# A change to a kernel

A Trainium2 kernel in raw Bass. Each change is traced through the code before it is run; then its result is given, and at the end why.

## The inputs

From the reference program:

~~~python
kernel_name = 'mk_lm_tower_d2_tok_ids512_r4_52d6c5'
~~~

The reference program's inputs, by name, type and shape:

~~~text
x: int32 [4, 1024]
mask_BS_i1_0: int32 [4, 1024]
L0_tok_tok_emb: float32 [8000, 128]
L0_tok_pos_emb: float32 [1024, 128]
L0_tok_Wq: float32 [2, 128, 128]
L0_tok_Wk: float32 [2, 128, 128]
L0_tok_Wv: float32 [2, 128, 128]
L0_tok_Wo: float32 [2, 128, 128]
L0_tok_bo: float32 [2, 128]
L0_tok_ln1_g: float32 [2, 128]
L0_tok_ln1_b: float32 [2, 128]
L0_tok_ln2_g: float32 [2, 128]
L0_tok_ln2_b: float32 [2, 128]
L0_tok_W1: float32 [2, 128, 512]
L0_tok_b1: float32 [2, 512]
L0_tok_W2: float32 [2, 512, 128]
L0_tok_b2: float32 [2, 128]
L0_attn_gamma: float32 [128]
L0_attn_beta: float32 [128]
L0_attn_w_xyz: float32 [128, 384]
L0_attn_b_xyz: float32 [384]
L0_attn_w_end: float32 [128, 128]
L0_attn_b_end: float32 [128]
L0_ffn_Wr: float32 [8, 128]
L0_ffn_W1: float32 [8, 512, 128]
L0_ffn_W2: float32 [8, 128, 512]
L1_attn_Wq: float32 [128, 128]
L1_attn_Wk: float32 [128, 64]
L1_attn_Wv: float32 [128, 64]
L1_ffn_gate_w: float32 [128, 16]
L1_ffn_gate_b: float32 [16]
L1_ffn_shared_w1: float32 [128, 192]
L1_ffn_shared_b1: float32 [192]
L1_ffn_shared_w2: float32 [96, 128]
L1_ffn_shared_b2: float32 [128]
L1_ffn_shared_act: float32 [5]
L1_ffn_expert_w1: float32 [16, 128, 192]
L1_ffn_expert_b1: float32 [16, 192]
L1_ffn_expert_w2: float32 [16, 96, 128]
L1_ffn_expert_b2: float32 [16, 128]
L1_ffn_expert_act: float32 [16, 5]
~~~

## The kernel

This version passes the check below. Parts that the changes do not touch are left out, as marked.

~~~python
from contextlib import ExitStack
import numpy as np
import concourse.bass as bass
from concourse import mybir
F32 = mybir.dt.float32
BF16 = mybir.dt.bfloat16
F32R = mybir.dt.float32r
I32 = mybir.dt.int32
ALU = mybir.AluOpType
ACT = mybir.ActivationFunctionType
AX_X = mybir.AxisListType.X
P = 128
B, T = 4, 1024
N = B * T
CH = 512
NCH = N // CH
# ... lines 17 to 23 left out
E1 = 16
# ... lines 25 to 39 left out
Z_ROWS = 4 * HD
# ... lines 41 to 52 left out
    before = dict(calls=0, mx=0, red=0, sc=0, items=0, qk=0, chain=0, init=0, oev=0, stores=0, z=0, rest_v=0, rest_p=0, rest_n=0)
# ... lines 54 to 91 left out
def at(n, step=1):
    return (n + CREDIT) * step
def build(nc, A):
    with ExitStack() as ctx:
# ... lines 96 to 100 left out
        def sems(prefix, names, dma=()):
            made = {}
            for n in list(names) + list(dma):
                made[n] = sem(f"{prefix}_{n}")
                credited.append((made[n], 16 if n in dma else 1))
            return made
# ... lines 107 to 113 left out
        g1_scr = scratch("g1_scr", (N // P, E1, P))
        xT = sb("xT", [P, N])
        hT = sb("hT", [P, N])
        ident = sb("ident", [P, P])
# ... lines 118 to 144 left out
        work = sb("work", [P, WORK])
        def area():
            used = [0]
            def take(shape, dt=F32, parts=P):
                n = int(np.prod(shape))
                words = n if dt in (F32, I32) else (n + 1) // 2
                v = work[0:parts, used[0]:used[0] + words]
                used[0] += words
                assert used[0] <= WORK, used[0]
                if dt != F32:
                    v = v.bitcast(dt)
                if len(shape) == 2:
                    v = v.rearrange("p (a b) -> p a b", a=shape[0])
                if len(shape) == 3:
                    v = v.rearrange("p (a b c) -> p a b c", a=shape[0], b=shape[1])
                return v
            return take
        bank = ctx.enter_context(nc.psum_tensor("bank", [P, 8, CH], F32))
# ... lines 163 to 168 left out
        s_settled = sem("settled")
# ... lines 170 to 173 left out
        def settled(eng):
            eng.sem_inc(s_settled, 1)
        def phase_end(eng, name, l=0):
# ... lines 177 to 190 left out
        take = area()
# ... lines 192 to 218 left out
            def body(b, p):
                settled(pool)
                pool.tensor_copy(em_cur[p], em_idx[:, bass.ds(b * TB, TB)]).then_inc(EM["cur"], 1)
                pool.wait_ge(EM["cur"], at(b + 1))
                settled(pool)
                for t in range(TB):
                    g, n = t % 4, b * TB + t
                    pool.wait_ge(EM["posed"], at(n + 1 - 4))
                    settled(pool)
                    pool.indirect_dma_start(out=em_row[g], out_offset=None, in_=A["tok"],
                                            in_offset=bass.IndirectOffsetOnAxis(ap=em_cur[p][:, t:t + 1], axis=0),
                                            ).then_inc(gathered[g], 16)
# ... lines 231 to 234 left out
            def body(b, p):
                for t in range(TB):
                    g, n = t % 4, b * TB + t
                    pe.wait_ge(EM["posed"], at(n + 1))
                    pe.wait_ge(EM["copied"], at(n + 1 - 4))
                    pe.transpose(bank[:, g, 0:P], em_sum[g], ident[:, :]).then_inc(EM["turned"], 1)
# ... lines 241 to 263 left out
            def body(b, p):
                for t in range(TB):
                    g, n = t % 4, b * TB + t
                    v.wait_ge(gathered[g], (b * (TB // 4) + t // 4 + 1) * 16)
                    v.wait_ge(EM["turned"], at(n + 1 - 4))
                    v.tensor_tensor(em_sum[g], em_row[g], em_pos[:, t, :], ALU.add).then_inc(EM["posed"], 1)
            em_batches(v, body)
        def em_act(act):
            def body(b, p):
                for t in range(TB):
                    g, n = t % 4, b * TB + t
                    act.wait_ge(EM["turned"], at(n + 1))
                    act.activation(xT[:, bass.ds(n * P, P)], bank[:, g, 0:P], ACT.Copy).then_inc(EM["copied"], 1)
            em_batches(act, body)
        take = area()
# ... lines 279 to 304 left out
        def ln_dve(v, S, base, src, gained=False):
            def norm(c):
# ... lines 307 to 309 left out
                v.tensor_tensor(out, ln_n[:, c, :], ln_t[:, c, :], ALU.mult).then_inc(S["norm"], 1)
            for c in range(NCH):
                v.wait_ge(S["mean"], at(base + c + 1))
                v.tensor_tensor(ln_c[:, c, :], src[:, c * CH:(c + 1) * CH], bank[:, c % 4, :],
                                ALU.subtract).then_inc(S["cent"], 1)
            for c in range(NCH):
                v.wait_ge(S["rstd"], at(base + c + 1))
                v.scalar_tensor_tensor(out=ln_t[:, c, :], in0=bank[:, 4 + c % 4, :], scalar=EPS,
                                       in1=ln_r[:, c, :], op0=ALU.add, op1=ALU.mult).then_inc(S["vr"], 1)
                v.tensor_tensor(ln_n[:, c, :], ln_c[:, c, :], ln_r[:, c, :], ALU.mult).then_inc(S["raw"], 1)
# ... lines 320 to 322 left out
        def ln_act(act, S, base, gain, weights=None):
# ... lines 324 to 377 left out
        def wait_stored(eng, S, l, g, i, p):
            eng.wait_ge(S[f"stored{p}"], at(g["before"]["stores"] + (l * (B // 2) + i) * g["stores"], 16))
        def qkv_pool(pool, S, l, g):
            R = QB[g["mode"]]
            def prepare(i, p):
# ... lines 383 to 392 left out
                pool.tensor_copy(R["h"][:, p, 0:g["pad"]],
                                 hT[:, bass.ds(b * T, 1)].broadcast_to([P, g["pad"]])).then_inc(S["h"], 1)
# ... lines 395 to 397 left out
            def body(i, p, more):
                if more:
                    prepare(i + p, 1 - p)
                for n, (kind, c, w) in enumerate(qkv_items(g)[:n_qk(g)]):
                    parts = R["qp" if kind == "q" else "kp"][p]
                    c0 = c + (g["pad"] if kind == "k" else 0)
                    pool.wait_ge(S["two"], at(g["before"]["qk"] + (l * B + 2 * i + p) * n_qk(g) + n + 1))
                    pool.tensor_tensor(parts[:, 2, c0:c0 + w], R["f"][:, n % 3, 0:w], parts[:, 1, c0:c0 + w],
                                       ALU.subtract).then_inc(S["q"], 1)
            prepare(0, 0)
            pairs(pool, body)
        def qkv_pe(pe, S, l, g, wq, wk, wv, wq2=None, wk2=None, bv=None):
            R = QB[g["mode"]]
            items = qkv_items(g)
            def body(i, p, more):
                b = 2 * i + p
                for n, (kind, c, w) in enumerate(items):
# ... lines 415 to 419 left out
                    if kind == "v":
                        for t in range(4):
                            hs = R["h"][:, p, (c + t) * g["qt"]:(c + t) * g["qt"] + P]
                            last = pe.matmul(bank[:, s, t * P:(t + 1) * P], hs, wv,
                                             start=True, stop=bv is None)
                            if bv is not None:
                                last = pe.matmul(bank[:, s, t * P:(t + 1) * P], ones_row[:, :], bv,
                                                 start=False, stop=True)
                    else:
                        x = hT[:, bass.ds(b * T + c, w)]
                        last = pe.matmul(bank[:, s, 0:w], wq if kind == "q" else wk, x,
                                         start=True, stop=True)
                        if wq2 is not None:
                            last = pe.matmul(bank[:, s + 1, 0:w], wq2 if kind == "q" else wk2,
                                             x, start=True, stop=True)
                    last.then_inc(S["mm"], 1)
# ... lines 436 to 438 left out
        def qkv_act(act, S, l, g, bq=0.0, bk=0.0):
            R = QB[g["mode"]]
            items = qkv_items(g)
            def body(i, p, more):
                b = 2 * i + p
                for n, (kind, c, w) in enumerate(items):
                    s = n % 3
                    m = g["before"]["items"] + (l * B + b) * len(items) + n
                    act.wait_ge(S["mm"], at(m + 1))
                    if kind == "v":
                        if c == 0:
                            wait_stored(act, S, l, g, i, p)
                        act.activation(R["v"][p][:, :, c:c + 4, :],
                                       bank[:, 2 * s, :].rearrange("p (t h d) -> p h t d", t=4, h=H),
                                       ACT.Copy).then_inc(S["evac"], 1)
                    else:
                        act.wait_ge(S["q"], at(g["before"]["qk"] + (l * B + b) * n_qk(g) + (n + 1 - 3 if n >= 3 else 0)))
                        last = act.activation(R["f"][:, s, 0:w], bank[:, 2 * s, 0:w], ACT.Identity,
                                              bias=bq if kind == "q" else bk)
                        if g["mode"] == "causal":
                            last = act.activation(R["f2"][:, s, 0:w], bank[:, 2 * s + 1, 0:w], ACT.Copy)
                        last.then_inc(S["evac"], 1)
# ... lines 461 to 498 left out
        def qkv_sp(sp, S, l, g):
            R = QB[g["mode"]]
            items = qkv_items(g)
            if g["mode"] == "causal":
                sp.dma_start(R["cos"], A["cos"].rearrange("a p t -> p a t")).then_inc(S["rope"], 16)
                sp.dma_start(R["sin"], A["sin"].rearrange("a p t -> p a t")).then_inc(S["rope"], 16)
# ... lines 505 to 507 left out
            def body(i, p, more):
                b = 2 * i + p
                n, stored = l * B + b, S[f"stored{p}"]
                sp.wait_ge(S["q"], at(g["before"]["qk"] + n * n_qk(g) + len(g["q_chunks"])))
                for j, part in enumerate(Q_PARTS):
                    sp.dma_start(q_stack[bass.ds(b * H, H), j * HD:(j + 1) * HD, 0:g["nq"]],
                                 R["qp"][p][:, part, 0:g["nq"]]).then_inc(stored, 16)
                sp.wait_ge(S["q"], at(g["before"]["qk"] + (n + 1) * n_qk(g)))
                for j, part in enumerate(K_PARTS):
                    sp.dma_start(k_stack[bass.ds(b * H, H), j * HD:(j + 1) * HD, 0:g["nk"]],
                                 R["kp"][p][:, part, 0:g["nk"]]).then_inc(stored, 16)
                sp.wait_ge(S["evac"], at(g["before"]["items"] + (n + 1) * len(items)))
                sp.dma_start(v_scr[bass.ds(b, 1), :, :, 0:g["nt"] * HD].rearrange("b h p x -> p (b h) x"),
                             R["v"][p][:, :, 0:g["nt"], :].rearrange("p h t d -> p h (t d)")).then_inc(stored, 16)
# ... lines 522 to 524 left out
        def first(g, l):
# ... lines 526 to 578 left out
        def make_rest(eng, S, l, g, i, j, t):
# ... lines 580 to 583 left out
            eng.wait_ge(S["exp"], at(m + 1))
            eng.wait_ge(S["pv"], at(m + 1 - 4))
            eng.tensor_tensor(R["rest"][t % 4][:, lo:T], R["p"][t % 4][:, lo:T], R["high"][t % 4][:, lo:T],
                              ALU.subtract).then_inc(S[name], 1)
        def attn_sp(sp, S, l, g):
            R = AB[g["mode"]]
            def load(i, j, start=False):
                u, s = g["slots"] * i + j, slot_sem(S, "load", j)
                rows = g["score_rows"]
# ... lines 593 to 596 left out
                sp.dma_start(R["q"][0:STACK, j, :],
                             q_stack[bass.ds(u, 1), :, 0:g["nq"]].rearrange("u r t -> (u r) t")).then_inc(s, 16)
                sp.dma_start(R["k"][0:rows, j, :],
                             k_stack[bass.ds(u, 1), 0:rows, 0:g["nk"]].rearrange("u r t -> (u r) t")).then_inc(s, 16)
                sp.dma_start(R["vc"][:, j, :, :].rearrange("p t d -> p (t d)"),
                             v_flat[bass.ds(u, 1), :, 0:g["nt"] * HD].rearrange("u p x -> (u p) x")).then_inc(s, 16)
            def row(i, j):
                s = slot_sem(S, "row", j)
                sp.wait_ge(S["split"], at(first(g, l) + g["slots"] * i + j + 1))
# ... lines 606 to 608 left out
            def store(i, j):
                u, s = g["slots"] * i + j, slot_sem(S, "z", j)
                sp.wait_ge(S["oev"], at(g["before"]["oev"] + (l * U + u + 1) * g["evacs"]))
                for x in g["z_parts"]:
# ... lines 613 to 616 left out
                    else:
                        sp.dma_start(z_scr[x][bass.ds(u, 1), :, :].rearrange("u d t -> (u d) t"), z).then_inc(s, 16)
            def body(i, j, ahead, more):
                if ahead and not g["late"]:
                    row(i + (j + 2) // g["slots"], (j + 2) % g["slots"])
                if more and g["late"]:
                    row(i + (j + 1) // g["slots"], (j + 1) % g["slots"])
                store(i, j)
# ... lines 625 to 640 left out
        def attn_pool(pool, S, l, g):
# ... lines 642 to 675 left out
            def split(i, j):
# ... lines 677 to 689 left out
                pool.tensor_tensor(part[2], rest, part[1], ALU.subtract).then_inc(S["split"], 1)
            def body(i, j, ahead, more):
                for t in range(g["steps"]):
                    if g["rest"][t] == "p":
                        make_rest(pool, S, l, g, i, j, t)
                    if more and t == 1 and g["late"]:
                        split(i + (j + 1) // g["slots"], (j + 1) % g["slots"])
                    if ahead and t == (0 if g["mode"] == "window" else 5):
                        values(i + (j + 2) // g["slots"], (j + 2) % g["slots"])
# ... lines 699 to 703 left out
        def attn_pe(pe, S, l, g):
# ... lines 705 to 709 left out
            def max_step(i, j, s):
# ... lines 711 to 715 left out
                if g["mode"] == "window":
                    pe.matmul(o[0:g["qt"], :], identb[0:g["qt"], 0:g["qt"]], band_q[0:g["qt"], :, :],
                              start=True, stop=False, skip_group_check=True)
                    for x in range(4):
                        c = (t + x) * g["qt"]
                        last = pe.matmul(o[0:g["qt"], x * P:(x + 1) * P], R["q"][0:sr, j, c:c + g["qt"]],
                                         R["k"][0:sr, j, c:c + P], start=False, stop=(x == 3),
                                         skip_group_check=True)
                else:
                    diagonal = g["mode"] == "causal" and k0 + w == (t + 1) * P
                    last = pe.matmul(o[:, 0:w], R["q"][0:sr, j, t * P:(t + 1) * P], R["k"][0:sr, j, k0:k0 + w],
                                     start=True, stop=True)
                    if diagonal:
                        last = pe.matmul(o[:, w - P:w], identb[:, :], causal_q[:, :], start=False, stop=True,
                                         skip_group_check=True)
                last.then_inc(S["mx"], 1)
            def turn_max(i, j):
# ... lines 733 to 735 left out
                pe.transpose(bank[0:g["nt"], (j * NS + NS - 1) % 2, 0:g["qt"]], R["m"][0:g["qt"], j % 4, 0:g["nt"]],
                             ident[0:g["qt"], 0:g["qt"]]).then_inc(S["mt"], 1)
            def score_step(i, j, t):
# ... lines 739 to 742 left out
                if g["mode"] == "window":
                    o = bank[:, 2 + t, 0:4 * g["qt"]]
                    pe.matmul(o, identb[:, :], band_k[:, :, :], start=True, stop=False, skip_group_check=True)
                    for x in range(4):
                        c = (4 * t + x) * g["qt"]
                        last = pe.matmul(o[:, x * g["qt"]:(x + 1) * g["qt"]], R["k"][0:er, j, c:c + P],
                                         R["q"][0:er, j, c:c + g["qt"]], start=False, stop=(x == 3),
                                         skip_group_check=True)
                else:
                    lo = t * P if g["mode"] == "causal" else 0
                    for half in range(2):
# ... lines 754 to 758 left out
                        last = pe.matmul(o[:, c0 - half * CH:CH], R["k"][0:er, j, t * P:(t + 1) * P],
                                         R["q"][0:er, j, c0:c1], start=True, stop=True)
                        if diagonal:
                            last = pe.matmul(o[:, c0 - half * CH:c0 - half * CH + P], identb[:, :],
                                             causal_k[:, :], start=False, stop=True, skip_group_check=True)
                last.then_inc(S["sc"], 1)
            def value_step(i, j, t):
# ... lines 766 to 773 left out
                if g["mode"] == "window":
                    for x in range(4):
                        last = pe.matmul(bank[0:Z_ROWS, 5 + t, x * g["qt"]:(x + 1) * g["qt"]],
                                         R["vf"][:, j % 4, 4 * t + x, :], R["p"][t][:, x * g["qt"]:(x + 1) * g["qt"]],
                                         start=True, stop=True)
                    last.then_inc(S["pv"], 1)
# ... lines 780 to 788 left out
                for half, c0, c1 in halves:
                    last = pe.matmul(bank[0:Z_ROWS, 6 + half, c0 - half * CH:CH], R["vr"][:, j % 4, t, :],
                                     R["rest"][t % 4][:, c0:c1], start=False,
                                     stop=(g["mode"] == "causal" or t == g["steps"] - 1), skip_group_check=True)
                last.then_inc(S["pv"], 1)
            def body(i, j, ahead, more):
                i2, j2 = i + (j + 2) // g["slots"], (j + 2) % g["slots"]
                for t in range(g["steps"]):
                    now = max_slice(g, t) if ahead else []
                    if more and t == 0 and g["late"]:
                        turn_max(i + (j + 1) // g["slots"], (j + 1) % g["slots"])
                    for x in range(3):
                        for s in now[x:x + 1]:
                            max_step(i2, j2, s)
                        if x == 0 and (more or t + g["ahead"] < g["steps"]):
                            score_step(*following(i, j, t, g["ahead"], g["steps"], g["slots"]))
                        if x == 1:
                            value_step(i, j, t)
                    if ahead and t == g["turn"] and not g["late"]:
                        turn_max(i2, j2)
# ... lines 809 to 855 left out
            def body(i, j, ahead, more):
                for t in range(g["steps"]):
                    if more or t + g["ahead"] < g["steps"]:
                        exp(*following(i, j, t, g["ahead"], g["steps"], g["slots"]))
                    if g["mode"] == "window" or t == g["steps"] - 1:
                        sums(i, j, t)
# ... lines 862 to 864 left out
        def attn_dve(v, S, l, g):
# ... lines 866 to 887 left out
            def split(i, j):
# ... lines 889 to 892 left out
                if g["late"]:
                    v.tensor_scalar(rest, mt, -1.0, None, ALU.mult).then_inc(S["red"], 1)
                    return
                part = [R["ap"][0:g["nt"], j % 4, x, 0:g["qt"]] for x in range(3)]
                v.tensor_scalar(part[0], mt, -1.0, None, ALU.mult).then_inc(S["chain"], 1)
                v.wait_ge(S["chain"], at(3 * u + 1))
                v.scalar_tensor_tensor(out=rest, in0=mt, scalar=-1.0, in1=part[0], op0=ALU.mult,
                                       op1=ALU.subtract).then_inc(S["red"], 1)
# ... lines 901 to 903 left out
                v.tensor_tensor(part[2], rest, part[1], ALU.subtract).then_inc(S["chain"], 1)
# ... lines 905 to 909 left out
            def body(i, j, ahead, more):
                i2, j2 = i + (j + 2) // g["slots"], (j + 2) % g["slots"]
                for t in range(g["steps"]):
                    now = max_slice(g, t) if ahead else []
                    if more and t == 0 and g["late"]:
                        split(i + (j + 1) // g["slots"], (j + 1) % g["slots"])
                    for s in now[0:1]:
                        maximum(i2, j2, s)
                    if more or t + 2 < g["steps"]:
                        rest_of(*following(i, j, t, 2, g["steps"], g["slots"]))
                    for s in now[1:]:
                        maximum(i2, j2, s)
                    if ahead and t == g["turn"] and not g["late"]:
                        split(i2, j2)
# ... lines 924 to 932 left out
        take = area()
# ... lines 934 to 946 left out
        def out_sp(sp, S, l, scramble=False, parts=True):
            for c in range(NCH):
# ... lines 949 to 951 left out
                for buf, src in ((ou_d, z_scr[3]), (ou_n, z_scr[0]), (ou_n1, z_scr[1]), (ou_n2, z_scr[2]))[
                        0:4 if parts else 2]:
                    if scramble:
                        rows = scrambled(src).rearrange("u s h r -> u (s h) r").rearrange(
# ... lines 956 to 961 left out
        def out_act(act, S, l, parts=True):
# ... lines 963 to 972 left out
        def out_pool(pool, S, l, parts=True):
            for c in range(NCH):
                n, g = l * NCH + c, c % OR
                if parts:
                    pool.wait_ge(*out_in(S, l, c, parts))
                    pool.tensor_tensor(ou_n[:, g, :], ou_n[:, g, :], ou_n1[:, g, :], ALU.add).then_inc(S["n1"], 1)
# ... lines 979 to 981 left out
                pool.tensor_tensor(ou_t[:, g, :], ou_d[:, g, :], ou_r[:, g, :], ALU.mult).then_inc(S["dr"], 1)
# ... lines 983 to 986 left out
        def out_dve(v, S, l, bias, project=True, parts=True):
            def raw(c):
                n, g = l * NCH + c, c % OR
                if parts:
                    v.wait_ge(S["n1"], at(n + 1 - LAYERS * NCH))
                    v.tensor_tensor(ou_n[:, g, :], ou_n[:, g, :], ou_n2[:, g, :], ALU.add).then_inc(S["n2"], 1)
# ... lines 993 to 996 left out
                v.tensor_tensor(ou_z[:, g, :], ou_n[:, g, :], ou_r[:, g, :], ALU.mult).then_inc(S["raw"], 1)
            def z(c):
# ... lines 999 to 1001 left out
                v.tensor_tensor(ou_z[:, g, :], ou_z[:, g, :], ou_t[:, g, :], ALU.mult).then_inc(S["z"], 1)
            def add(c):
                n, g = l * NCH + c, c % OR
                x = xT[:, c * CH:(c + 1) * CH]
                if project:
                    v.wait_ge(S["mm"], at(n + 1))
                    v.scalar_tensor_tensor(out=x, in0=bank[:, g, :], scalar=bias, in1=x, op0=ALU.add,
                                           op1=ALU.add).then_inc(S["x"], 1)
                else:
                    v.wait_ge(S["z"], at(n + 1))
                    v.tensor_tensor(x, x, ou_z[:, g, :], ALU.add).then_inc(S["mm"], 1)
# ... lines 1013 to 1026 left out
        take = area()
        ff_r = take([2, FB, CH])
        FF_NAMES = ["up", "act", "down", "x"]
        def ffn_pe(pe, S, l):
# ... lines 1031 to 1035 left out
            def down(c, g):
                pe.wait_ge(S["x"], at(l * NCH + c + 1 - 2))
                for k in range(FB):
                    pe.wait_ge(S["act"], at((l * NCH + c) * FB + k + 1))
                    last = pe.matmul(bank[:, 4 + g, :], w_tok2[:, k, :], ff_r[:, g, k, :],
                                     start=(k == 0), stop=(k == FB - 1))
                last.then_inc(S["down"], 1)
# ... lines 1043 to 1051 left out
        def ffn_act(act, S, l):
            with act.Fori(0, NCH // 2) as i:
                for g in range(2):
                    c = l * NCH + 2 * i + g
                    act.wait_ge(S["down"], at(c + 1 - 2))
# ... lines 1057 to 1060 left out
        def ffn_dve(v, S, l):
            with v.Fori(0, NCH // 2) as i:
                for g in range(2):
                    v.wait_ge(S["down"], at(l * NCH + 2 * i + g + 1))
                    x = xT[:, bass.ds((2 * i + g) * CH, CH)]
                    v.scalar_tensor_tensor(out=x, in0=bank[:, 4 + g, :], scalar=vec_tok[:, 5:6], in1=x,
                                           op0=ALU.add, op1=ALU.add).then_inc(S["x"], 1)
        NT_ = N // P
        take = area()
# ... lines 1070 to 1077 left out
        def gate_pe(pe, S, E, wr):
            with pe.Fori(0, NCH // 2) as i:
                for g in range(2):
# ... lines 1081 to 1087 left out
                    for t in range(4):
                        last = pe.transpose(bank[:, 2 + g, t * E:(t + 1) * E], ga_l[0:E, g, t * P:(t + 1) * P],
                                            ident[0:E, 0:E])
                    last.then_inc(S["turn"], 1)
            pe.wait_ge(S["gates"], at(1))
            for x in range(NT_ * E // P):
                last = pe.transpose(bank[:, 4, x * P:(x + 1) * P], ga_buf[5][:, x * P:(x + 1) * P], ident[:, :])
            last.then_inc(S["rows"], 1)
# ... lines 1096 to 1105 left out
        def gate_dve(v, S, E):
            lt, key, order, first, second, w = gate_views(E)
# ... lines 1108 to 1114 left out
            def pick(one, source, top):
                link(v.tensor_reduce(top, source, AX_X, ALU.max))
                link(v.tensor_tensor(key, source, wide(top), ALU.is_equal))
                link(v.tensor_tensor(key, key, order, ALU.mult))
# ... lines 1119 to 1122 left out
            with v.Fori(0, NCH // 2) as i:
                for g in range(2):
                    n = 2 * i + g
                    v.wait_ge(S["turn"], at(n + 1))
                    v.tensor_copy(ga_buf[0][:, bass.ds(n * 4 * E, 4 * E)], bank[:, 2 + g, 0:4 * E]
                                  ).then_inc(S["tok"], 1)
            v.wait_ge(S["tok"], at(NCH))
            pick(first, lt, ga_m[0])
            link(v.tensor_scalar(w, first, -1.0, 1.0, ALU.mult, ALU.add))
            link(v.tensor_tensor(w, w, lt, ALU.mult))
            link(v.scalar_tensor_tensor(out=w, in0=first, scalar=-BIG, in1=w, op0=ALU.mult, op1=ALU.add))
            pick(second, w, ga_m[1])
            link(v.tensor_tensor(w, first, second, ALU.add))
            link(v.tensor_tensor(key, lt, wide(ga_m[0]), ALU.subtract))
            v.sem_inc(S["shift"], 1)
            v.wait_ge(S["exp"], at(1))
            link(v.tensor_tensor(key, key, w, ALU.mult))
            link(v.tensor_reduce(ga_m[2], key, AX_X, ALU.add))
            link(v.reciprocal(ga_m[3], ga_m[2]))
            v.tensor_tensor(w, key, wide(ga_m[3]), ALU.mult).then_inc(S["gates"], 1)
            v.wait_ge(S["rows"], at(1))
            n = NT_ * E // P
            v.tensor_copy(ga_out[:, 0:n, :], bank[:, 4, 0:n * P].rearrange("p (a b) -> p a b", a=n)
                          ).then_inc(S["copied"], 1)
        def gate_sp(sp, S, E, scr):
            sp.wait_ge(S["copied"], at(1))
# ... lines 1149 to 1151 left out
        SPLIT = sems("split", ["w_high", "w_low", "h_in", "h_high", "h_low"], ["raw"])
        take = area()
        take([5 * 1024])
        raw_w = take([E0 * FF])
        W_PIECES = 4
        def split_sizes(which):
            return (E0 * FF, 2 * (E1 + 1) * I1)[which]
        def w_part(which, x):
            n = split_sizes(which)
            return r_work[:, x * n:(x + 1) * n]
        def h_part(p, x):
            return r_work[:, 8192 + (2 * p + x) * CH:8192 + (2 * p + x + 1) * CH]
        def weights_split(pool, which):
            n = split_sizes(which) // W_PIECES
            high, low = w_part(which, 0), w_part(which, 1)
            pool.wait_ge(SPLIT["raw"], at(1 if which == 0 else 3, 16))
            for x in range(W_PIECES):
                c = slice(x * n, (x + 1) * n)
                pool.tensor_scalar(high[:, c], raw_w[:, c], 1.0, None, ALU.mult).then_inc(SPLIT["w_high"], 1)
            for x in range(W_PIECES):
# ... lines 1172 to 1194 stand in the diff
                body(NCH // 2 - 1, p, 1 - p)
        take = area()
        mo_r = take([2, FB, CH])
        mo_g = take([4, CH])
        mo_t = take([2, CH])
        MO_NAMES = ["up", "act", "down", "t", "x"]
        MO_DMA = ["g0", "g1", "g2", "g3"]
        def moe_sp(sp, S):
            with sp.Fori(0, NCH) as c:
                for e in range(E0):
                    sp.wait_ge(S["t"], at(c * E0 + e + 1 - 4))
                    sp.dma_start(mo_g[:, e % 4, :].rearrange("p (t q) -> p t q", t=4),
                                 g0_scr[bass.ds(c * 4, 4), e, :].partition_broadcast(P)
                                 ).then_inc([S["g0"], S["g1"], S["g2"], S["g3"]][e % 4], 16)
        def moe_pool(pool):
            def body(i, p, left):
                if left == 2:
                    pool.wait_ge(MO["up"], at((2 * i + p + 1) * E0 * FB))
                    settled(pool)
                    input_split(pool, 0, i + 1, p)
            input_split(pool, 0, 0, 0)
            input_split(pool, 0, 0, 1)
            chunk_pairs(pool, body)
        def moe_pe(pe, S):
            def up(i, p, e):
                c = 2 * i + p
                if e == 0:
                    pe.wait_ge(SPLIT["h_low"], at(c + 1))
# ... lines 1223 to 1226 left out
            def down(c, e):
                n = c * E0 + e
                pe.wait_ge(S["t"], at(n + 1 - 2))
                for k in range(FB):
                    pe.wait_ge(S["act"], at(n * FB + k + 1))
                    last = pe.matmul(bank[:, 4 + e % 2, :], w_e2[:, e, k, :], mo_r[:, e % 2, k, :],
                                     start=(k == 0), stop=(k == FB - 1))
                last.then_inc(S["down"], 1)
            def body(i, p, left):
                for e in range(E0):
                    if e < E0 - 1:
                        up(i, p, e + 1)
                    elif left:
                        up(i + p, 1 - p, 0)
                    down(2 * i + p, e)
            up(0, 0, 0)
            chunk_pairs(pe, body)
        def moe_act(act, S):
            settled(act)
            act.preload_act_table(ACT.Gelu)
            with act.Fori(0, NCH) as c:
                for e in range(E0):
                    n = c * E0 + e
                    act.wait_ge(S["down"], at(n + 1 - 2))
# ... lines 1251 to 1253 left out
        def moe_dve(v, S):
            with v.Fori(0, NCH) as c:
                for e in range(E0):
                    n = c * E0 + e
                    v.wait_ge(S["down"], at(n + 1))
                    v.wait_ge([S["g0"], S["g1"], S["g2"], S["g3"]][e % 4], at(c * 2 + e // 4 + 1, 16))
                    v.wait_ge(S["x"], at(n + 1 - 2))
                    v.tensor_tensor(mo_t[:, e % 2, :], bank[:, 4 + e % 2, :], mo_g[:, e % 4, :],
                                    ALU.mult).then_inc(S["t"], 1)
                    v.wait_ge(S["t"], at(n + 1))
                    x = xT[:, bass.ds(c * CH, CH)]
                    v.tensor_tensor(x, x, mo_t[:, e % 2, :], ALU.add).then_inc(S["x"], 1)
        E2 = E1 + 1
        ROWS = E2 * I1
        KB = -(-ROWS // P)
        GB = E1 * I1 // P
        take = area()
        sw_w2 = take([KB, P])
        sw_p = take([7, KB])
        sw_c = take([2, KB])
        sw_n = take([2, KB])
        sw_eb = take([P])
        sw_cw = take([CH])
# ... lines 1277 to 1279 left out
        sw_sg = take([3, CH])
        sw_ut = take([3, CH])
        sw_u = take([5, CH])
        sw_t = take([2, CH])
        sw_o = take([3, CH])
        SW_NAMES = ["prep", "ones", "hg", "hu", "gt", "ut", "gg", "clip", "u", "sg", "t", "o", "down", "x"]
        SW_DMA = ["w", "g0", "g1", "g2", "g3", "cw"]
        def rows(k):
            return min(P, ROWS - k * P)
        def over(c, k, r):
            if k >= r:
                return at(c * KB + k + 1 - r)
            last = max(x for x in range(KB) if x % r == k)
            return at(c * KB + last + 1 - KB)
        def slot(k, r):
            return k % r if k < GB else r
        def over_slot(c, k, r):
            if k >= GB:
                return at(c * KB)
            if k >= r:
                return at(c * KB + k + 1 - r)
            last = max(x for x in range(GB) if x % r == k)
            return at(c * KB + last + 1 - KB)
        def segments(k):
            out, r = [], k * P
            while r < (k + 1) * P:
                end = min((k + 1) * P, (r // I1 + 1) * I1)
                out.append((r - k * P, end - r, r // I1))
                r = end
            return out
        def swi_sp(sp, S):
            for dst, src in ((sw_w2, A["sw2"]), (sw_p, A["sact"]),
                             (sw_eb[0:E2], A["sb2"])):
# ... lines 1313 to 1322 stand in the diff
                                     g1_scr[bass.ds(c * 4, 4), e, :].partition_broadcast(n)
                                     ).then_inc([S["g0"], S["g1"], S["g2"], S["g3"]][k % 4], 16)
        def swi_pool(pool, S):
            pool.memset(sw_cw[0:E2, :], 1.0).then_inc(S["ones"], 1)
            def body(i, p, left):
                c = 2 * i + p
                for k in range(GB):
                    pool.wait_ge(S["clip"], at(c * KB + k + 1))
                    pool.wait_ge([S["g0"], S["g1"], S["g2"], S["g3"]][k % 4],
# ... lines 1332 to 1343 stand in the diff
                m, c = rows(k), 2 * i + p
                if k == 0:
                    pe.wait_ge(SPLIT["h_low"], at(NCH + c + 1))
                for x, (done, read) in enumerate(((S["hg"], S["gt"]), (S["hu"], S["ut"]))):
                    w = slice(x * ROWS + k * P, x * ROWS + k * P + m)
# ... lines 1349 to 1369 stand in the diff
            chunk_pairs(pe, body)
        def swi_act(act, S):
            act.wait_ge(S["prep"], at(1))
            act.activation(sw_c, sw_c, ACT.Exp, scale=-1.0).then_inc(S["prep"], 1)
            act.wait_ge(S["prep"], at(2))
            act.activation(sw_c, sw_c, ACT.Ln, bias=one_t[:, 0:1]).then_inc(S["prep"], 1)
            act.preload_act_table(ACT.Sigmoid)
            def move(c, k):
                for x, (ready, done, read, dst) in enumerate(((S["hg"], S["gt"], S["gg"], sw_gt),
                                                              (S["hu"], S["ut"], S["clip"], sw_ut))):
                    m = rows(k)
                    act.wait_ge(ready, at(c * KB + k + 1))
                    act.wait_ge(read, over(c, k, 3))
                    act.activation(dst[0:m, k % 3, :], bank[0:m, 3 * x + k % 3, :], ACT.Identity,
                                   bias=sw_p[0:m, x, k:k + 1]).then_inc(done, 1)
            def chunk(c, more):
                for k in range(KB):
                    if k + 2 < KB:
                        move(c, k + 2)
                    elif more:
                        move(c + 1, k + 2 - KB)
                    m = rows(k)
                    act.wait_ge(S["gg"], at(c * KB + k + 1))
                    act.wait_ge(S["t"], over_slot(c, k, 2))
                    act.activation(sw_sg[0:m, slot(k, 2), :], sw_gg[0:m, slot(k, 4), :], ACT.Sigmoid,
                                   scale=sw_p[0:m, 2, k:k + 1]).then_inc(S["sg"], 1)
# ... lines 1396 to 1398 left out
            with act.Fori(0, NCH - 1) as c:
                chunk(c, True)
            chunk(NCH - 1, False)
        def swi_dve(v, S):
            raw = sw_p[:, 5:7, :]
            v.wait_ge(S["w"], at(3, 16))
            v.scalar_tensor_tensor(out=sw_c, in0=raw, scalar=-1.0, in1=raw, op0=ALU.mult,
                                   op1=ALU.max).then_inc(S["prep"], 1)
            v.wait_ge(S["prep"], at(3))
            v.scalar_tensor_tensor(out=sw_c, in0=raw, scalar=0.0, in1=sw_c, op0=ALU.max,
                                   op1=ALU.add).then_inc(S["prep"], 1)
            v.wait_ge(S["prep"], at(4))
            v.tensor_scalar(sw_n, sw_c, -1.0, None, ALU.mult).then_inc(S["prep"], 1)
            for x, part in enumerate((sw_n[:, 1, :], sw_c[:, 1, :], sw_p[:, 1, :])):
                v.wait_ge(S["prep"], at(5 + x))
                v.tensor_tensor(part, part, sw_p[:, 4, :], ALU.add).then_inc(S["prep"], 1)
            v.wait_ge(S["prep"], at(8))
            def clip(c, k):
                n, m = c * KB + k, rows(k)
                v.wait_ge(S["gt"], at(n + 1))
                v.wait_ge(S["t"], over_slot(c, k, 4))
                v.tensor_scalar(sw_gg[0:m, slot(k, 4), :], sw_gt[0:m, k % 3, :], sw_c[0:m, 0, k:k + 1],
                                sw_n[0:m, 0, k:k + 1], ALU.min, ALU.max).then_inc(S["gg"], 1)
                v.wait_ge(S["ut"], at(n + 1))
                v.wait_ge(S["o"], over_slot(c, k, 4))
                v.tensor_scalar(sw_u[0:m, slot(k, 4), :], sw_ut[0:m, k % 3, :], sw_c[0:m, 1, k:k + 1],
                                sw_n[0:m, 1, k:k + 1], ALU.min, ALU.max).then_inc(S["clip"], 1)
            def product(c, k):
                n, m = c * KB + k, rows(k)
                v.wait_ge(S["sg"], at(n + 1))
                v.scalar_tensor_tensor(out=sw_t[0:m, k % 2, :], in0=sw_sg[0:m, slot(k, 2), :],
                                       scalar=sw_p[0:m, 3, k:k + 1], in1=sw_gg[0:m, slot(k, 4), :],
                                       op0=ALU.mult, op1=ALU.mult).then_inc(S["t"], 1)
                v.wait_ge(S["t"], at(n + 1))
                if k < GB:
                    v.wait_ge(S["u"], at(c * GB + k + 1))
# ... lines 1435 to 1487 stand in the diff
        AT = sems("attn", AT_NAMES, AT_DMA)
        OU = sems("out", OU_NAMES, OU_DMA)
        FT = sems("ffn_tok", FF_NAMES)
        G0, G1 = (sems(x, GA_NAMES, GA_DMA) for x in ("gate0", "gate1"))
        MO = sems("moe", MO_NAMES, MO_DMA)
        SW = sems("swi", SW_NAMES, SW_DMA)
        RE = sems("res", ["x"])
        v_flat = v_scr.rearrange("b h p x -> (b h) p x")
        N_W = 11
        ln_at = lambda k: NCH * k
        def vt(i):
            return vec_tok[:, i:i + 1]
        def va(i):
            return vec_a0[:, i:i + 1]
        def started(eng, k):
            for s, step in credited[k::5]:
                eng.sem_inc(s, CREDIT * step)
            eng.sem_inc(s_credit, 1)
            eng.wait_ge(s_credit, 5)
        block = ctx.enter_context(nc.Block())
        @block.sync
        def _(sp):
            started(sp, 1)
            em_sp(sp)
            for dst, src in ((w_a0, A["a0_w"]), (vec_a0, A["a0_v"]), (bv_a0, A["a0_bv"]), (w_a1, A["a1_w"]),
                             (wr0, A["wr0"]), (wr1, A["wr1"]), (br1, A["br1"])):
# ... lines 1514 to 1516 left out
            with sp.Fori(0, LAYERS) as l:
                for dst, src in ((w_tok, A["tok_w"]), (w_tok1, A["tok_w1"]), (w_tok2, A["tok_w2"]),
                                 (vec_tok, A["tok_v"]), (b1_tok, A["tok_b1"])):
                    shape = "o p a b -> (o p) a b" if len(dst.shape) == 3 else "o p a -> (o p) a"
                    s = src[bass.ds(l, 1)]
# ... lines 1522 to 1536 left out
            sp.dma_start(w_e2[:], A["e2"]).then_inc(s_w, 16)
# ... lines 1538 to 1542 left out
            sp.dma_start(raw_w, A["e1"].rearrange("p e f -> p (e f)")).then_inc(SPLIT["raw"], 16)
# ... lines 1544 to 1555 left out
            for x, src in enumerate((A["sw1g"], A["sw1u"])):
                sp.dma_start(raw_w[:, x * ROWS:(x + 1) * ROWS], src).then_inc(SPLIT["raw"], 16)
# ... lines 1558 to 1702 left out
        def _(v):
# ... lines 1704 to 1722 left out
            with v.Fori(0, NCH) as c:
                x = xT[:, bass.ds(c * CH, CH)]
                v.tensor_tensor(x, x, hT[:, bass.ds(c * CH, CH)], ALU.add).then_inc(RE["x"], 1)
# ... lines 1726 to 1820 left out
def kernel(**inputs):
# ... lines 1822 to 1827 left out
    def blocks(rows):
        short = -len(rows) % P
        rows = np.concatenate([rows, np.zeros((short, rows.shape[1]), rows.dtype)])
# ... lines 1831 to 1877 left out
~~~

## The check

Each version is built for the chip and then run in the instruction-level simulator with its race detector on. The run must end, and the outputs must be finite and agree with the reference within bounds. A version can fail by a data race, a semaphore race, a deadlock, NaN or inf, wrong values, a read of memory that it has not written, or a refusal by the build. The simulator fills memory that was never written with NaN and refuses most reads of bytes that still belong to an earlier tile.

## Change 1, to the kernel above

~~~diff
--- before.py
+++ after.py
@@ -1172,23 +1172,26 @@
                 c = slice(x * n, (x + 1) * n)
                 pool.wait_ge(SPLIT["w_high"], at(which * W_PIECES + x + 1))
                 pool.tensor_tensor(low[:, c], raw_w[:, c], high[:, c], ALU.subtract).then_inc(SPLIT["w_low"], 1)
-        def input_split(pool, which, i, p):
+        def input_split(pool, which, i, p, step=None):
             c = 2 * i + p
             h = h_chunk[:, :]
-            pool.wait_ge(SPLIT["h_low"], at(which * NCH + c))
-            settled(pool)
-            pool.tensor_copy(h, hT[:, bass.ds(c * CH, CH)]).then_inc(SPLIT["h_in"], 1)
-            pool.wait_ge(SPLIT["h_in"], at(which * NCH + c + 1))
-            settled(pool)
-            pool.tensor_scalar(h_part(p, 0), h, 1.0, None, ALU.mult).then_inc(SPLIT["h_high"], 1)
-            pool.wait_ge(SPLIT["h_high"], at(which * NCH + c + 1))
-            pool.tensor_tensor(h_part(p, 1), h, h_part(p, 0), ALU.subtract).then_inc(SPLIT["h_low"], 1)
+            if step in (None, 0):
+                pool.wait_ge(SPLIT["h_low"], at(which * NCH + c))
+                settled(pool)
+                pool.tensor_copy(h, hT[:, bass.ds(c * CH, CH)]).then_inc(SPLIT["h_in"], 1)
+            if step in (None, 1):
+                pool.wait_ge(SPLIT["h_in"], at(which * NCH + c + 1))
+                settled(pool)
+                pool.tensor_scalar(h_part(p, 0), h, 1.0, None, ALU.mult).then_inc(SPLIT["h_high"], 1)
+            if step in (None, 2):
+                pool.wait_ge(SPLIT["h_high"], at(which * NCH + c + 1))
+                pool.tensor_tensor(h_part(p, 1), h, h_part(p, 0), ALU.subtract).then_inc(SPLIT["h_low"], 1)
         def split_product(pe, out, high, low, p):
             pe.matmul(out, high, h_part(p, 0), start=True, stop=False)
             pe.matmul(out, high, h_part(p, 1), start=False, stop=False)
             return pe.matmul(out, low, h_part(p, 0), start=False, stop=True)
-        def chunk_pairs(eng, body):
-            with eng.Fori(0, NCH // 2 - 1) as i:
+        def chunk_pairs(eng, body, start=0):
+            with eng.Fori(start, NCH // 2 - 1) as i:
                 for p in range(2):
                     body(i, p, 2)
             for p in range(2):
@@ -1313,10 +1316,12 @@
                 sp.dma_start(dst, src).then_inc(S["w"], 16)
             sp.wait_ge(S["ones"], at(1))
             with sp.Fori(0, NCH) as c:
-                sp.wait_ge(S["down"], at(c * KB))
-                sp.dma_start(sw_cw[0:E1, :].rearrange("e (t q) -> e t q", t=4),
-                             g1_scr[bass.ds(c * 4, 4), :, :].rearrange("t e q -> e t q")).then_inc(S["cw"], 16)
                 for k in range(GB):
+                    if k == 4:
+                        sp.wait_ge(S["down"], at(c * KB))
+                        sp.dma_start(sw_cw[0:E1, :].rearrange("e (t q) -> e t q", t=4),
+                                     g1_scr[bass.ds(c * 4, 4), :, :].rearrange("t e q -> e t q")
+                                     ).then_inc(S["cw"], 16)
                     sp.wait_ge(S["u"], at(c * GB + k + 1 - 4))
                     for r, n, e in segments(k):
                         sp.dma_start(sw_g[r:r + n, k % 4, :].rearrange("p (t q) -> p t q", t=4),
@@ -1332,12 +1337,11 @@
                                  at(2 * (c * (GB // 4) + k // 4 + 1), 16))
                     pool.tensor_tensor(sw_u[:, k % 4, :], sw_u[:, k % 4, :], sw_g[:, k % 4, :],
                                        ALU.mult).then_inc(S["u"], 1)
-                if left == 2:
-                    pool.wait_ge(S["hu"], at((c + 1) * KB))
-                    settled(pool)
-                    input_split(pool, 1, i + 1, p)
+                    if left and k in (3, 5, 7):
+                        pool.wait_ge(S["hu"], at(c * KB))
+                        settled(pool)
+                        input_split(pool, 1, i + p, 1 - p, (k - 3) // 2)
             input_split(pool, 1, 0, 0)
-            input_split(pool, 1, 0, 1)
             chunk_pairs(pool, body)
         def swi_pe(pe, S):
             def hidden(i, p, k):
@@ -1349,21 +1353,22 @@
                     pe.wait_ge(read, over(c, k, 3))
                     split_product(pe, bank[0:m, 3 * x + k % 3, :], w_part(1, 0)[:, w], w_part(1, 1)[:, w], p
                                   ).then_inc(done, 1)
-            def down(c, k):
+            def down(c, p, k):
                 if k == 0:
-                    pe.wait_ge(S["x"], at(c))
+                    pe.wait_ge(S["x"], at(c + 1 - 2))
+                if k == KB - 1:
                     pe.wait_ge(S["cw"], at(c + 1, 16))
-                    pe.matmul(bank[:, 6, :], sw_eb[0:E2, :], sw_cw[0:E2, :], start=True, stop=False)
+                    pe.matmul(bank[:, 6 + p, :], sw_eb[0:E2, :], sw_cw[0:E2, :], start=False, stop=False)
                 pe.wait_ge(S["o"], at(c * KB + k + 1))
-                pe.matmul(bank[:, 6, :], sw_w2[0:rows(k), k, :], sw_o[0:rows(k), k % 3, :],
-                          start=False, stop=(k == KB - 1)).then_inc(S["down"], 1)
+                pe.matmul(bank[:, 6 + p, :], sw_w2[0:rows(k), k, :], sw_o[0:rows(k), k % 3, :],
+                          start=(k == 0), stop=(k == KB - 1)).then_inc(S["down"], 1)
             def body(i, p, left):
                 for k in range(KB):
                     if k + 3 < KB:
                         hidden(i, p, k + 3)
                     elif left:
                         hidden(i + p, 1 - p, k + 3 - KB)
-                    down(2 * i + p, k)
+                    down(2 * i + p, p, k)
             pe.wait_ge(S["w"], at(3, 16))
             for k in range(3):
                 hidden(0, 0, k)
@@ -1435,53 +1440,49 @@
                 v.wait_ge(S["down"], over(c, k, 3))
                 v.tensor_tensor(sw_o[0:m, k % 3, :], sw_t[0:m, k % 2, :], sw_u[0:m, slot(k, 4), :],
                                 ALU.mult).then_inc(S["o"], 1)
-            def chunk(c, more):
+            def add(c, p):
+                v.wait_ge(S["down"], at((c + 1) * KB))
+                x = xT[:, bass.ds(c * CH, CH)]
+                v.tensor_tensor(x, x, bank[:, 6 + p, :], ALU.add).then_inc(S["x"], 1)
+            def body(i, p, left, first=False):
+                c = 2 * i + p
                 for k in range(KB):
                     if k + 2 < KB:
                         clip(c, k + 2)
-                    elif more:
+                    elif left:
                         clip(c + 1, k + 2 - KB)
                     product(c, k)
-                v.wait_ge(S["down"], at((c + 1) * KB))
-                x = xT[:, bass.ds(c * CH, CH)]
-                v.tensor_tensor(x, x, bank[:, 6, :], ALU.add).then_inc(S["x"], 1)
+                    if k == 1 and not (first and p == 0):
+                        add(c - 1, 1 - p)
             clip(0, 0)
             clip(0, 1)
-            with v.Fori(0, NCH - 1) as c:
-                chunk(c, True)
-            chunk(NCH - 1, False)
+            body(0, 0, 2, first=True)
+            body(0, 1, 2, first=True)
+            chunk_pairs(v, body, start=1)
+            add(NCH - 1, 1)
         take = area()
-        fi_s = take([2, CH])
-        fi_o = take([2, CH])
-        FI = sems("fi", ["staged", "turned", "copied"], ["out0", "out1"])
+        fi_o = take([NCH, CH])
+        FI = sems("fi", ["turned", "by_act", "by_dve"], ["out"])
+        def fin_pe(pe):
+            for c in range(NCH):
+                for t in range(4):
+                    last = pe.transpose(bank[:, c, t * P:(t + 1) * P], xT[:, c * CH + t * P:c * CH + (t + 1) * P],
+                                        ident[:, :])
+                last.then_inc(FI["turned"], 1)
+        def fin_act(act):
+            for c in range(0, NCH, 2):
+                act.wait_ge(FI["turned"], at(c + 1))
+                act.activation(fi_o[:, c, :], bank[:, c, :], ACT.Copy).then_inc(FI["by_act"], 1)
         def fin_dve(v):
-            with v.Fori(0, NCH // 2) as i:
-                for g in range(2):
-                    v.wait_ge(FI["turned"], at(2 * i + g + 1 - 2))
-                    v.tensor_copy(fi_s[:, g, :], xT[:, bass.ds((2 * i + g) * CH, CH)]).then_inc(FI["staged"], 1)
-        def fin_pe(pe):
-            with pe.Fori(0, NCH // 2) as i:
-                for g in range(2):
-                    pe.wait_ge(FI["staged"], at(2 * i + g + 1))
-                    pe.wait_ge(FI["copied"], at(2 * i + g + 1 - 2))
-                    for t in range(4):
-                        last = pe.transpose(bank[:, g, t * P:(t + 1) * P], fi_s[:, g, t * P:(t + 1) * P], ident[:, :])
-                    last.then_inc(FI["turned"], 1)
-        def fin_act(act):
-            with act.Fori(0, NCH // 2) as i:
-                for g in range(2):
-                    act.wait_ge(FI["turned"], at(2 * i + g + 1))
-                    act.wait_ge(FI["out0"] if g == 0 else FI["out1"], at(i, 16))
-                    act.activation(fi_o[:, g, :], bank[:, g, :], ACT.Copy).then_inc(FI["copied"], 1)
+            for c in range(1, NCH, 2):
+                v.wait_ge(FI["turned"], at(c + 1))
+                v.tensor_copy(fi_o[:, c, :], bank[:, c, :]).then_inc(FI["by_dve"], 1)
         def fin_sp(sp):
-            with sp.Fori(0, NCH // 2) as i:
-                for g in range(2):
-                    sp.wait_ge(FI["copied"], at(2 * i + g + 1))
-                    sp.dma_start(A["out"][bass.ds((2 * i + g) * CH, CH), :].rearrange("(t q) d -> q t d", q=P),
-                                 fi_o[:, g, :].rearrange("p (t d) -> p t d", t=4)
-                                 ).then_inc(FI["out0"] if g == 0 else FI["out1"], 16)
-            sp.wait_ge(FI["out0"], at(NCH // 2, 16))
-            sp.wait_ge(FI["out1"], at(NCH // 2, 16))
+            for c in range(NCH):
+                sp.wait_ge(FI["by_act"] if c % 2 == 0 else FI["by_dve"], at(c // 2 + 1))
+                sp.dma_start(A["out"][c * CH:(c + 1) * CH, :].rearrange("(t q) d -> q t d", q=P),
+                             fi_o[:, c, :].rearrange("p (t d) -> p t d", t=4)).then_inc(FI["out"], 16)
+            sp.wait_ge(FI["out"], at(NCH, 16))
         win, full, causal = (GEO[m] for m in ("window", "full", "causal"))
         LN = sems("ln", LN_NAMES)
         QKV = sems("qkv", QK_NAMES, QK_DMA)
~~~

### Trace

1. Hunks in order.
 - `input_split` gains `step` and is cut into copy, high part and low part (`h_chunk`, `h_part`, `SPLIT` semaphores). `chunk_pairs` gains `start`.
 - `swi_sp` moves the `sw_cw` load from before k=0 to k=4.
 - `swi_pool` spreads the next chunk's split over k = 3, 5, 7, replaces its wait on `S["hu"]`, and drops the early `input_split(pool, 1, 0, 1)`.
 - `down` in `swi_pe` uses banks 6 and 7 by p. The bias matmul moves to k = KB-1, and the wait on `S["x"]` is loosened.
 - `swi_dve` defers the add of chunk c-1 to chunk c, after k=1, and runs by pairs.
 - The final phase drops `fi_s`, `staged`, `copied`, `out0` and `out1`. It takes `fi_o` of eight chunks, banks 0 to 7, and splits the copies between ACT and DVE.

2. Constants. NCH = 4096/512 = 8. The pool wait counts `2 * (c * (GB // 4) + k // 4 + 1)` gathers per slot, so two segments per block, which fits I1 = 64. Then ROWS = 17*64 = 1088, KB = 9, GB = 8. So k = 3, 5, 7 all lie inside `range(GB)`, and the steps come out as 0, 1, 2.

3. Which chunk does the split prepare? `input_split(pool, 1, i + p, 1 - p, ...)`: for i=0, p=0 it gives chunk 1 in half 1; for i=0, p=1 it gives chunk 2 in half 0; for i=3, p=0 (left = 1) chunk 7. For i=3, p=1, left = 0 and nothing runs. With the initial chunk 0, all eight are made once, in order.

4. May `h_part(1-p)` still be read? It held chunk c-1. The new wait is `S["hu"]` at `at(c * KB)`, the last `hu` of chunk c-1. The gate product of each k is issued before the up product, and the TensorE page of the Trainium skill states that matmuls complete in program order. All readers of that half have therefore finished. For c=0 the half belonged to the earlier MoE phase; the removed early split also wrote it with no wait beyond that phase's end.

5. Is `h_chunk` safe over three separated steps? Step 0 for chunk c+1 waits `h_low` at `at(8 + c + 1)`, so the previous low part, its last reader, is done. Step 1 waits `h_in` at the same chunk, step 2 waits `h_high`. The products in between touch `sw_u` and `sw_g` only. The GpSimd self-dependences keep their semaphores.

6. Does the delay close a cycle? PE at k=6 of chunk c calls `hidden` for block 0 of c+1, which waits `h_low` at `at(NCH + c + 2)`, met by Pool's step 2 at k=7.
 Pool k=7 needs `clip` at c*9+8. DVE issues `clip(c, 7)` at its k=5, after `product(c, 4)`. That clip needs ACT's `move(c, 7)` at ACT's k=5, hence PE's `hidden` 7, issued at PE's k=4. `product(c, 4)` needs u(4) and down(1), both earlier. PE's down(5) needs o(5), which follows clip 7 on DVE and needs u(5) from Pool, also earlier. Nothing on Pool's path to step 2 needs PE's k=6. The gathers for k=7 need u(3). No cycle.

7. SP at k=4 waits `S["down"]` at `at(c * KB)`. For c=1 this is nine: down(0, 8). Does that need anything SP issues later? It needs o(0, 8), and k=8 uses no `u`. PE first runs `hidden` for blocks 0 to 2 of chunk 1, which need `h_low` from Pool's chunk 0, k=7, fed by gathers issued earlier. It also needs `cw` at `at(1, 16)`, issued in chunk 0. Progress holds.

8. Is `sw_cw` overwritten under its reader? The bias matmul now precedes the k=8 matmul of the same chunk; `down` reaching c*9 follows that k=8 matmul, and PE completion is in order, so the read is over. The ones row is set by `memset` and awaited by `S["ones"]`. PE waits `cw` at c+1, and the next load is not issued until that chunk is done, so no second DMA can fill the count.

9. PSUM group in banks 6 and 7. Hidden products use `3 * x + k % 3`, banks 0 to 5, so bank 7 is free. At k=0 `start=True` clears the bits of the whole bank and overwrites [128, 512]; k=1..7 add, the bias adds with `start=False`, k=8 closes. The bias contracts over 17 rows of both operands, giving the same 128 by 512 output. The PSUM page's rule that the first matmul of a group carries the flag is met, and the two open groups never share a bank.

10. Reuse of banks. `down` for chunk c waits `S["x"]` at `at(c - 1)`, so adds 0..c-2 are done, and c-2 used the same bank. For c=0 and 1 the target is met by the credit. DVE reads bank 6+(1-p) for c-1 while PE writes bank 6+p: distinct banks.

11. DVE add. In body c, k=1, `add(c - 1, 1 - p)` waits down at c*9. PE reaches down(c-1, 8) after `hidden(c, 2)`, which needs `gt`/`ut` of chunk c-1 block 8, moved by ACT at k=6 of c-1. DVE holds no earlier debt, so this proceeds. Trips: `body(0, 0)` with `first` skips; `body(0, 1)` adds chunk 0 from bank 6; the loop i=1, 2 adds 1..4; the tail i=3 adds 5, 6; `add(NCH - 1, 1)` adds 7 from bank 7. Eight adds, each in the right bank. `left` is 2, then 1, then 0, so `clip(c + 1, ...)` stops before chunk 8.

12. Final phase. `fi_o` is 8*512 = 4096 words at offset 0, while the same `work` already holds more than 5120, so it fits. PE writes bank c; ACT reads even banks, DVE odd banks, after `turned` at c+1. PE has moved on to another bank, and no bank is written twice. SP waits `by_act` or `by_dve` at c//2+1: c=0 gives 1, c=7 gives 4, matching four increments each. `FI["out"]` is awaited only at the full 8, so mixed DMA increments cannot mislead. Operands are F32 transposes into F32 PSUM, 128 by 128, all legal.

13. Without `staged`, what orders PE's read of `xT` after DVE's last write? No line inside `fin_pe` does. It must come from the boundary before the phase. The calls and the body of `phase_end` are left out. Old `fin_dve` wrote `fi_s` at offset 0 of `work`, where `sw_w2` lies and PE reads it, with only a credited `turned` wait of its own; if the final phase follows the swi phase, that needed an ordering of DVE behind PE from before `fin_dve`. The boundary before the phase must also cover banks 0 to 5 read by ACT and banks 6 and 7 read by DVE. Whether it also orders PE behind DVE's last add is not visible; no printed line shows a gap.

14. Weighing. Every swi hazard closes on a counted wait, and no wait has lost its producer. The riskiest new access is PE's direct read of `xT` in the final phase, whose ordering rests on the left-out phase boundary; within printed code the riskiest is the write of `h_part(1-p)`, closed by `pool.wait_ge(S["hu"], at(c * KB))`. If it fails, a race on `xT` is likeliest. The forecast is a pass.

Verdict before the run: it passes the check (chance of passing: 84 in 100).

### Result

The version failed with a data race.

~~~text
RaceCondition: Single-core race (core 0)
WRITE(work) without proper synchronization with prior op READ(work) which is DVE instruction #2895, but this WRITE is only synchronized with DVE instructions through #2894.
Prior Instruction I-15857 : DVE TensorTensor wait:S[swi_down]>=14 out=[dt.float32@work_set+15247:[[20992, 96], [1, 512]]] in=[dt.float32@work_set+14223:[[20992, 96], [1, 512]], dt.float32@work_set+13711:[[20992, 96], [1, 512]]] op=AluOpType.mult  update:S[swi_o]++1
Current Instruction I-15865 : DVE TensorScalarPtr wait:S[swi_sg]>=18 out=[dt.float32@work_set+14223:[[20992, 128], [1, 512]]] in=[dt.float32@work_set+8591:[[20992, 128], [1, 512]], dt.float32@work_set+1703:[[20992, 128], [1, 1]], dt.float32@work_set+6031:[[20992, 128], [1, 512]]] op0=AluOpType.mult reverse0=False op1=AluOpType.mult reverse1=False apply_transpose=False is_tensor_scalar_addr=False is_scalar_tensor_tensor=True is_tensor_tensor_scan=False negate_second_output=False  update:S[swi_t]++1
Prior Instruction Traceback:
  File
~~~

## Trying a fix

The message, cut off after "File", names two DVE instructions. With CREDIT = 4, the prior one's 96 rows and `down` target 14 fit KB = 13: `over(0, 12, 3)` is 10 plus 4. It is the `sw_o` product of chunk 0, k = 12, reading `sw_t` slot 12 % 2 = 0. The current one waits `sg` at 18 = 13 + 1 + 4, so it is `product(1, 0)`, rewriting slot 0. KB is odd, so neighbouring products share a slot, and only `t` of the earlier product has been awaited. Before the change, `chunk` ended by waiting for `down` at `(c + 1) * KB`, which followed that read; moving this wait into `add`, called after k = 1, exposed it. A wait on `o` for all earlier products, at k = 0, restores the order and keeps the deferred add. Within a chunk, the next product's wait on its own `t` already covers the reuse.

~~~diff
--- before.py
+++ after.py
@@ -1431,4 +1431,6 @@
             def product(c, k):
                 n, m = c * KB + k, rows(k)
+                if k == 0:
+                    v.wait_ge(S["o"], at(n))
                 v.wait_ge(S["sg"], at(n + 1))
                 v.scalar_tensor_tensor(out=sw_t[0:m, k % 2, :], in0=sw_sg[0:m, slot(k, 2), :],
~~~

At k = 0 the target is `at(c * KB)`, the count after `o` of the previous chunk's k = 12, so the named read is over before slot 0 is rewritten. DVE issued those increments earlier, so no cycle is added; for chunk 0 the credit meets the target. `sw_o`, `sw_gg`, `sw_u` and `sw_sg` wrap under `over` or `over_slot`. The remaining risk is a hidden fault in the final phase, where PE reads `xT` behind a boundary that is left out; a pass is likelier. Chance of passing: 85 in 100.

The patched version passed the check.

The pass confirms that a wait on `S["o"]` at `at(n)` for k = 0 closes the fault, though the patched version was not run on a chip. It cures it and keeps the deferred add. DVE gives up only the overlap of a chunk's first product with its own last `sw_o` product of the chunk before. The printed code shows no second place to mend. The run also bore out the left-out boundary that the forecast doubted.

## Why change 1 failed

The rule that decides the case, that a DVE write needs proper synchronization with an earlier DVE read of the same bytes, is the message's. Two `clip` instructions stand between read and write, and the Trainium skill's PSUM page calls the VectorE queue strict FIFO, so likely only the checker objects; no run on a chip has tested it.

The trace in hindsight. Step 11 followed the moved `add` for deadlock, bank and count, but never asked what the removed wait at the chunk's end had protected. Step 14 then claimed "Every swi hazard closes on a counted wait"; no step visited `sw_t`. Running `product(c, KB - 1)` into `product(c + 1, 0)` by hand shows slot 0 twice in a row, even with the trace's own KB of 9. `over_slot`, for the first blocks of a chunk (k < r), reaches the chunk before only through block GB-1 at most.

Step 2 is also false: two segments per block fit an `I1` of 96 as well as 64, and the message's 96 partitions settle 96, so ROWS is 1632, KB 13 and GB 12. The nines of steps 6, 7, 8 and 11 should be 13, and step 6's PE block 6 should be 10. The last block, 8 in steps 7, 8 and 9 and in step 11's `down(c-1, 8)`, should be 12, and step 9's k=1..7 should be 1..11. Step 11's `gt`/`ut` block 8, moved by ACT at k=6, should be block 11, moved at k=9. KB is odd in both cases, so the fault does not depend on that slip.

To carry over. When an end-of-iteration wait is moved later, list every buffer whose reuse it ordered, and run the last and first trips of each ring: with an odd trip count, a two-slot ring indexed by `k % 2` uses one slot twice running.
